# A change to a kernel

A Trainium2 kernel in raw Bass. Each change is traced through the code before it is run; then its result is given, and at the end why.

## The inputs

From the reference program:

~~~python
kernel_name = 'mk_xattn_ffn_d2_seqx_r4_0787e5'
~~~

The reference program's inputs, by name, type and shape:

~~~text
x: float32 [2, 1024, 256]
ctx_1024: float32 [2, 77, 256]
L0_xattn_Wq: float32 [256, 16, 64]
L0_xattn_Wk: float32 [256, 16, 64]
L0_xattn_Wv: float32 [256, 16, 64]
L0_xattn_scale_q: float32 [64]
L0_xattn_scale_k: float32 [64]
L0_xattn_Wo: float32 [16, 64, 256]
L0_xattn_bo: float32 [256]
L0_ffn_router_w: float32 [256, 8]
L0_ffn_w_in: float32 [8, 256, 256]
L0_ffn_b_in: float32 [8, 256]
L0_ffn_w_out: float32 [8, 256, 256]
L0_ffn_b_out: float32 [8, 256]
L1_xattn_W: float32 [256, 512]
L1_xattn_b: float32 [256]
L1_ffn_router_w: float32 [8, 256]
L1_ffn_router_b: float32 [8]
L1_ffn_w1: float32 [8, 1024, 256]
L1_ffn_b1: float32 [8, 1024]
L1_ffn_w2: float32 [8, 256, 1024]
L1_ffn_b2: float32 [8, 256]
~~~

## The kernel

This version passes the check below. Parts that the changes do not touch are left out, as marked.

~~~python
import math
from contextlib import ExitStack
import concourse.bass as bass
from concourse import mybir
F32, F16, I32, U32 = mybir.dt.float32, mybir.dt.float16, mybir.dt.int32, mybir.dt.uint32
ALU = mybir.AluOpType
ACT = mybir.ActivationFunctionType
AX = mybir.AxisListType
P = 128
RSQRT_SEED = 0x5F3759DF
def product(shape):
    r = 1
    for n in shape:
        r *= n
    return r
def carve(region, at, shape, dt):
    size = 2 if dt == F16 else 4
    end = at + product(shape) * size
    v = region[:, at // 4:(end + 3) // 4]
    if dt != F32:
        v = v.bitcast(dt)
    if len(shape) > 1:
        names = [f"d{n}" for n in range(len(shape))]
        v = v.rearrange(f"p ({' '.join(names)}) -> p {' '.join(names)}", **dict(zip(names[1:], shape[1:])))
    return v, end
class LayerNorm:
    def __init__(self, n, sem, region, at, ps, D):
        self.n, self.ps = n, ps
        self.full32, at = carve(region, at, [2, D], F32)
        self.rows, at = carve(region, at, [2, 2 * D], F16)
        self.xT, at = carve(region, at, [2, 2 * D // P, P], F16)
# ... lines 32 to 41 left out
def build(nc, x, ctx_t, wq, wk, wv, scale_q, scale_k, wo, bo, rw0, w_in0, b_in0, w_out0, b_out0,
          cw1_t, cw2_t, cb, rw1_t, rb1, w1_t, b1, w2_t, b2, out):
    T, D = x.shape
    DC = D // P
    NT = T // P
    NB = 2
    L = ctx_t.shape[1] // NB
    DH = scale_q.shape[0]
    HE = wq.shape[1]
    NH = HE // DH
    NP = NH // 2
    PW = 2 * L
    NS = NH * L
    KC = math.ceil(NS / P)
    E = rw0.shape[1]
    H0, H1 = w_in0.shape[2], w1_t.shape[2]
    SW = 2 * P
    NSLOT = (2 * T + E * (SW - 1)) // SW
    NQ = 2 * NSLOT
    WS = 64.0
    PS = 1024.0
    LN_EPS, RMS_EPS = 1e-5, 1e-6
    CH = 1024
    NEG = -3.0e38
    VW_FIRST = 12
    VW_STEP = 4
    AHEAD = 2
    RING = 4
    with ExitStack() as ctx:
        def sb(name, shape, dt):
            return ctx.enter_context(nc.sbuf_tensor(name, shape, dt))
        sems = {}
        def sem(name):
            if name not in sems:
                sems[name] = ctx.enter_context(nc.semaphore(name))
            return sems[name]
        W1R = sb("w1_region", [P, 16384], F32)
        W2R = sb("w2_region", [P, 16384], F32)
        WBR = sb("wb_region", [P, 8192], F32)
        X = sb("x_res", [P, NT, D], F32)
        SLR = sb("slot_region", [P, 4096], F32)
        STG = sb("staging", [P, 2, CH], F32)
        w1s, _ = carve(W1R, 0, [E * 2 * DC * H1], F16)
        w2s, _ = carve(W2R, 0, [E * 2 * (H1 // P) * D], F16)
        wb_in, at = carve(WBR, 0, [E * 2 * DC * H0], F16)
        wb_out, at = carve(WBR, at, [E * 2 * (H0 // P) * D], F16)
        PSUM = ctx.enter_context(nc.psum_tensor("banks", [P, 8, 512], F32))
        bank = [PSUM[:, i, :] for i in range(8)]
        def half(k, n):
            return bank[k][:, 256 * n:256 * n + 256].bitcast(F16).rearrange("p (a b) -> p a b", b=P)
        zt, at = carve(W1R, 0, [NP, NB, 2 * P + PW], F32)
        pb2, at = carve(W1R, at, [KC * P], F32)
        vwf, at = carve(W1R, at, [2, D], F32)
# ... lines 95 to 97 left out
        ctx_s, at = carve(W1R, ln1.end, [DC, NB * L], F32)
        cw2, at = carve(W1R, at, [DC, D], F32)
        cmb, at = carve(W1R, at, [DC, NB, P], F32)
        cmean, at = carve(W1R, at, [DC, NB], F32)
        route0, _ = carve(W1R, ln1.end, [1600], F32)
        assert at <= 65536
        wk_s, at = carve(WBR, 0, [DC, HE], F32)
        wv_s, at = carve(WBR, at, [DC, HE], F32)
        wo_s, at = carve(WBR, at, [NP, D], F32)
        assert at <= 32768
        wq_h, at = carve(W2R, 0, [DC, HE], F16)
        wq_l, at = carve(W2R, at, [DC, HE], F16)
        kbh, at = carve(W2R, at, [NP, NB, 2, L], F16)
        kbl, at = carve(W2R, at, [NP, NB, 2, L], F16)
        vw, at = carve(W2R, at, [NB, KC, 2, D], F16)
        qsq, at = carve(W2R, at, [NP, P], F32)
        pb01, at = carve(W2R, at, [2, KC * P], F32)
        qh, at = carve(W2R, at, [NP, P], F16)
        ql, at = carve(W2R, at, [NP, P], F16)
        pth_at = at
        pth, at = carve(W2R, at, [KC, P], F16)
        ptl, at = carve(W2R, at, [KC, P], F16)
        bo_row, at = carve(W2R, at, [D], F32)
        ident_f, at = carve(W2R, at, [P], F32)
        heads2, at = carve(W2R, at, [P], F32)
# ... lines 123 to 128 left out
        before = sb("before", [P, P], F32)
# ... lines 130 to 148 left out
        gates = sb("gates", [P, 2, NT], F32)
        slots = sb("slots", [P, NT, 2], U32)
        index = sb("index", [P, NQ], U32)
        expert = sb("expert", [P, 2, NSLOT], I32)
        rows_dram = nc.dram_tensor("normed_rows", [T, 2 * D], F16).ap()
        y_dram = nc.dram_tensor("sorted_y", [NQ * P, D], F32).ap()
# ... lines 155 to 160 left out
        PRE = len(chunks)
# ... lines 162 to 167 left out
        B_CH = len(chunks)
# ... lines 169 to 179 left out
        NCH = len(chunks)
        A_CH = 16
        LATE = 2 * (per // CH)
        def staged(k):
            hi = chunks[k][1]
            v = STG[:, k % 2, 0:product(hi.shape[1:])]
            if len(hi.shape) == 3:
                v = v.rearrange("p (a b) -> p a b", a=hi.shape[1])
            return v
        moes = []
        for layer, (H, wa, wb, b_s) in enumerate(((H0, wb_in, wb_out, b_in0_s), (H1, w1s, w2s, b1_s))):
            m = Moe()
            m.H, m.HC, m.wa, m.wb, m.b = H, H // P, wa, wb, b_s
            m.HH = m.HC // 2
            m.rows, at = carve(SLR, 0, [RING, 2, 2 * D], F16)
            m.xT, at = carve(SLR, at, [2, 2 * DC, SW], F16)
            m.y, at = carve(SLR, at, [2, 2, D], F32)
            if layer == 0:
                m.g, at = carve(W1R, 65536 - 8192, [2, m.HH, SW], F32)
                m.hh, at = carve(W1R, at, [2, m.HC, SW], F16)
# ... lines 200 to 206 left out
                assert at <= 32768
            moes.append(m)
        NG_BUF = 3
        yg, at = carve(WBR, 0, [NG_BUF, 2, D], F32)
        ln2 = LayerNorm(2, sem, WBR, at, half(0, 0), D)
        ln3 = LayerNorm(3, sem, WBR, ln2.end, half(1, 0), D)
        route1, at = carve(SLR, 0, [1600], F32)
        onehot1, at = carve(SLR, at, [2 * NT, P], F16)
        assert ln3.end <= 24576 and at <= 16384
        yg1, _ = carve(WBR, 0, [8, 2, D], F32)
        routes = [route0, route1]
        onehots = [onehot0, onehot1]
        GP = 4
        groups = [(a, min(a + GP, KC)) for a in range(0, KC, GP)]
        NG = len(groups)
        score_banks = PSUM[:, 3:6, 0:6 * L].rearrange("p b (h k) -> p b h k", k=L)
        SSQ = bank[5][:, 320:320 + NH]
        LOG = bank[5][:, 400:400 + E]
        q_ps = PSUM[:, 1:3, :].rearrange("p b (j t) -> p (b j) t", t=P)
        o_ps = bank[0][:, 0:D]
        c_ps = bank[6][:, 0:D]
        FULL = NP // 3
        LAST = slice(FULL * 6, NH)
        def hidden(m, a):
            return PSUM[:, 1 + 2 * a:3 + 2 * a, :].rearrange("p b (c t) -> p (b c) t", t=SW)[:, 0:m.HH, :]
        block = ctx.enter_context(nc.Block())
        @block.sync
        def _(sp):
            def load(dst, src, name):
                sp.dma_start(dst, src).then_inc(sem(name), 16)
            def stage(k):
                if k >= 2:
                    sp.wait_ge(sem(f"chunk_lo{k % 2}"), k // 2)
                loaded = sem(f"chunk_loaded{k % 2}")
                src = chunks[k][0]
                if src is None:
                    n = DC * E
                    for layer, w in enumerate((rw0, rw1_t)):
                        sp.dma_start(STG[:, k % 2, layer * n:(layer + 1) * n].rearrange("p (c e) -> p c e", c=DC),
                                     w.rearrange("(c p) e -> p c e", p=P)).then_inc(
                            loaded if layer else sem("router_loaded"), 16)
                    return
                dst = STG[:, k % 2, 0:product(src.shape[1:])]
                if len(src.shape) == 3:
                    dst = dst.rearrange("p (a b) -> p a b", a=src.shape[1])
                if len(src.shape) == 4:
                    dst = dst.rearrange("p (e a b) -> p e a b", e=src.shape[1], a=src.shape[2])
                    sp.dma_start(dst[:, 0], src[:, 0]).then_inc(sem(f"chunk_part{k % 2}"), 16)
                    sp.dma_start(dst[:, 1], src[:, 1]).then_inc(loaded, 16)
                    return
                sp.dma_start(dst, src).then_inc(loaded, 16)
# ... lines 258 to 283 left out
            def keep_rows(o, i):
                sp.wait_ge(o.lo, i + 1)
                sp.dma_start(rows_v[i], o.rows[:, i % 2, :]).then_inc(sem(f"rows_kept{o.n}_{i % 2}"), 16)
# ... lines 287 to 291 left out
            yv = y_dram.rearrange("(j a p) d -> j p a d", a=2, p=P)
            def keep_y(layer, j):
                sp.wait_ge(sem(f"y_ready{layer}"), j + 1)
                sp.dma_start(yv[j], moes[layer].y[:, j % 2]).then_inc(sem(f"y_kept{layer}_{j % 2}"), 16)
            sp.wait_ge(sem("routed"), 1)
            load(moes[0].b2, b_out0.partition_broadcast(P), "b2_loaded0")
            for j in range(NSLOT + 3):
                if PRE + A_CH + 2 + j < NCH - LATE + 2:
                    stage(PRE + A_CH + 2 + j)
                if j >= 3:
                    keep_y(0, j - 3)
            for k in range(NCH - LATE + 2, NCH):
                stage(k)
            load(moes[1].b2, b2.partition_broadcast(P), "b2_loaded1")
            for i in range(NT):
                keep_rows(ln3, i)
            for j in range(NSLOT):
# ... lines 309 to 315 left out
        def _(pool):
            g = nc.gpsimd
            chain = [0]
            def link(ins):
                chain[0] += 1
                ins.then_inc(sem("pool_chain"), 1)
                pool.wait_ge(sem("pool_chain"), chain[0])
# ... lines 323 to 346 left out
            g.iota(iota_r[:, :], pattern=[[1, P]], base=0, channel_multiplier=0,
                   allow_small_or_imprecise_dtypes=True).then_inc(sem("consts_ready"), 1)
            def split_lo(k):
                pool.wait_ge(sem("chunk_scaled"), k // 2 + 1)
                g.tensor_tensor(chunks[k][2], staged(k), chunks[k][1], ALU.subtract).then_inc(sem("chunk_lo0"), 1)
            def vw_lo(n):
                pool.wait_ge(sem("vw_hi"), n + 1)
                g.tensor_tensor(vw[:, n // KC, n % KC, 1, :], vwf[:, n % 2, :], vw[:, n // KC, n % KC, 0, :],
                                ALU.subtract).then_inc(sem("vw_ready"), 1)
            def norm(o, i):
                pool.wait_ge(o.var, i + 1)
                r = rv[:, o.n, i % 2, :]
                link(g.tensor_tensor(r[:, 0:1], mv[:, o.n, i % 2, 1:2], neghalf[:, :], ALU.pow))
                link(g.tensor_scalar(r[:, 1:2], mv[:, o.n, i % 2, 0:1], -1.0, 1.0, ALU.mult, ALU.mult))
                if i >= 2:
                    pool.wait_ge(o.lo, i - 1)
                g.tensor_scalar(o.full32[:, i % 2, :], X[:, i, :], r[:, 1:2], r[:, 0:1], ALU.add, ALU.mult).then_inc(
                    o.full, 1)
            def rstd(o, i):
                pool.wait_ge(o.var, i + 1)
                if i >= 2:
                    pool.wait_ge(o.full, i - 1)
                r = rv[:, o.n, i % 2, :]
                link(g.tensor_tensor(r[:, 0:1], mv[:, o.n, i % 2, 1:2], neghalf[:, :], ALU.pow))
                g.tensor_scalar(r[:, 1:2], mv[:, o.n, i % 2, 0:1], r[:, 0:1], -1.0, ALU.mult, ALU.mult).then_inc(o.rstd, 1)
            def q_rms(i):
                pool.wait_ge(sem("q_ms"), i + 1)
                v = rq[:, i % 2, :]
                link(g.tensor_tensor(v, v, neghalf[:, 0:1].to_broadcast([P, NH]), ALU.pow))
            def p_rows(i):
                return pb[i % 3][:, 0:NS].rearrange("p (h k) -> p h k", k=L)
            def scale_scores(i):
                pool.wait_ge(sem("scores_shifted"), i + 1)
                g.tensor_tensor(p_rows(i), p_rows(i), rq[:, i % 2, :, None].to_broadcast([P, NH, L]),
                                ALU.mult).then_inc(sem("scores_scaled"), 1)
            def norm_weights(i):
                pool.wait_ge(sem("row_sums"), i + 1)
                g.tensor_tensor(p_rows(i), p_rows(i), rs[:, :, None].to_broadcast([P, NH, L]),
                                ALU.mult).then_inc(sem("weights_ready"), 1)
# ... lines 386 to 403 left out
            def gather_rows(layer, j):
                m = moes[layer]
                for a in range(2):
                    if j >= RING:
                        pool.wait_ge(sem(f"slot_tr{layer}"), j - RING + 1)
                    q = 2 * j + a
                    g.indirect_dma_start(
                        out=m.rows[:, j % RING, a, :], out_offset=None, in_=rows_dram,
                        in_offset=bass.IndirectOffsetOnAxis(ap=index[:, q:q + 1], axis=0)).then_inc(
                        sem(f"rows_gathered{layer}_{j % RING}"), 16)
            def slot_rows(layer):
                pool.wait_ge(sem("routed"), layer + 1)
# ... lines 416 to 428 left out
            def gather_y(layer, i, ring):
                n = ring.shape[1]
                for c in range(2):
                    if i >= n:
                        pool.wait_ge(sem(f"y_used{layer}"), 2 * (i - n) + c + 1)
                    g.indirect_dma_start(
                        out=ring[:, i % n, c, :], out_offset=None, in_=y_dram,
                        in_offset=bass.IndirectOffsetOnAxis(ap=slots[:, i, c:c + 1], axis=0)).then_inc(
                        sem(f"y_gathered{layer}_{i % n}"), 16)
# ... lines 438 to 452 left out
        def _(act):
            s_ = nc.scalar
            def split_hi(k):
                act.wait_ge(sem(f"chunk_loaded{k % 2}"), 16 * (k // 2 + 1))
                if chunks[k][0] is None:
                    act.wait_ge(sem("router_loaded"), 16)
                elif len(chunks[k][0].shape) == 4:
                    n = sum(1 for c in range(k % 2, k + 1, 2) if chunks[c][0] is not None and len(chunks[c][0].shape) == 4)
                    act.wait_ge(sem(f"chunk_part{k % 2}"), 16 * n)
                s_.activation(chunks[k][1], staged(k), ACT.Copy, scale=WS).then_inc(sem(f"chunk_hi{k % 2}"), 1)
                if k % 2 == 0:
                    act.wait_ge(sem("chunk_hi0"), k // 2 + 1)
                    s_.activation(staged(k), staged(k), ACT.Copy, scale=WS).then_inc(sem("chunk_scaled"), 1)
# ... lines 466 to 477 left out
            def k_hi():
                act.wait_ge(sem("k_normed"), 1)
                act.wait_ge(sem("kb_zeroed"), 1)
                for h in range(2):
                    rows = slice(h * DH, (h + 1) * DH)
                    s_.activation(kbh[rows, :, :, h, :], kf[rows].rearrange("p j (b k) -> p j b k", b=NB),
                                  ACT.Copy).then_inc(sem("kb_hi"), 1)
            def vw_hi(n):
                act.wait_ge(sem("vw_done"), n + 1)
                if n >= 2:
                    act.wait_ge(sem("vw_ready"), n - 1)
                s_.activation(vwf[:, n % 2, :], bank[6 + n % 2][:, 0:D], ACT.Copy, scale=WS)
                s_.activation(vw[:, n // KC, n % KC, 0, :], bank[6 + n % 2][:, 0:D], ACT.Copy, scale=WS).then_inc(
                    sem("vw_hi"), 1)
            def norm(o, i):
                act.wait_ge(o.rstd, i + 1)
                if i >= 2:
                    act.wait_ge(o.lo, i - 1)
                r = rv[:, o.n, i % 2, :]
                s_.activation(o.full32[:, i % 2, :], X[:, i, :], ACT.Identity, bias=r[:, 1:2], scale=r[:, 0:1]).then_inc(
                    o.full, 1)
            def norm_hi(o, i):
                act.wait_ge(o.full, i + 1)
                if i >= 2:
                    act.wait_ge(o.tr, i - 1)
                    if o.n in (1, 3):
                        act.wait_ge(sem(f"rows_kept{o.n}_{i % 2}"), 16 * (i // 2))
                s_.activation(o.rows[:, i % 2, 0:D], o.full32[:, i % 2, :], ACT.Copy).then_inc(o.hi, 1)
            def columns(o, i, user):
                act.wait_ge(o.tr, i + 1)
                if i >= 2:
                    act.wait_ge(sem(user), i - 1)
                s_.activation(o.xT[:, i % 2], o.ps, ACT.Copy).then_inc(o.cols, 1)
            def q_hi(i):
                act.wait_ge(sem("q_done"), i + 1)
                if i >= 1:
                    act.wait_ge(sem("scores_done"), i)
                s_.activation(qh, q_ps, ACT.Copy).then_inc(sem("q_hi"), 1)
                if i >= 1:
                    act.wait_ge(sem("ssq_done"), i)
                s_.activation(qsq, q_ps, ACT.Square, scale=1.0 / WS).then_inc(sem("q_sq"), 1)
            def exp(i):
                act.wait_ge(sem("scores_scaled"), i + 1)
                v = pb[i % 3][:, 0:NS]
                s_.activation(v, v, ACT.Exp, scale=1.0 / (WS * WS)).then_inc(sem("exp_done"), 1)
            def pt_hi(i, n):
                a, b = groups[n]
                act.wait_ge(sem("weights_tr"), NG * i + n + 1)
                if i >= 1:
                    act.wait_ge(sem("attn_done"), i)
                s_.activation(pth[:, a:b, :], bank[6 + (NG * i + n) % 2][:, 0:(b - a) * P].rearrange(
                    "p (c t) -> p c t", t=P), ACT.Copy).then_inc(sem("pt_hi"), 1)
            for n in range(VW_FIRST):
                vw_hi(n)
# ... lines 532 to 558 left out
                    split_hi(PRE + s - 6)
            def route(layer):
                act.wait_ge(sem("route_shift"), layer + 1)
                r = routes[layer]
                s_.activation(r[:, 0:NT * E], r[:, 0:NT * E], ACT.Exp).then_inc(sem("route_exp"), 1)
                s_.activation(r[:, 1152:1152 + NT], r[:, 1152:1152 + NT], ACT.Exp).then_inc(sem("route_exp"), 1)
            def gelu(layer, j, a):
                m = moes[layer]
                v = m.g[:, a]
                act.wait_ge(sem(f"h_biased{layer}"), 2 * j + a + 1)
                s_.activation(v, v, ACT.Gelu_apprx_tanh).then_inc(sem(f"gelu{layer}"), 1)
                act.wait_ge(sem(f"gelu{layer}"), 2 * j + a + 1)
                if j >= 2:
                    act.wait_ge(sem(f"slot_y{layer}"), j - 1)
                s_.activation(m.hh[:, j % 2, a * m.HH:(a + 1) * m.HH, :], v, ACT.Copy).then_inc(sem(f"h_hi{layer}"), 1)
            route(0)
            act.wait_ge(sem("routed"), 1)
            for s in range(NSLOT + 1):
                if s >= 1:
                    gelu(0, s - 1, 0)
                    gelu(0, s - 1, 1)
                if s < NSLOT and PRE + A_CH + s < NCH - LATE:
                    split_hi(PRE + A_CH + s)
            late = list(range(NCH - LATE, NCH))
            act.wait_ge(sem("y_ready0"), NSLOT)
            for s in range(NT + 7):
                if 0 <= s - 3 < NT:
                    columns(ln2, s - 3, "linear_done")
                if 0 <= s - 6 < NT:
                    columns(ln3, s - 6, "logits_done1")
# ... lines 589 to 592 left out
                    norm(ln3, s - 5)
                    norm_hi(ln3, s - 5)
                if s < len(late):
                    split_hi(late[s])
            route(1)
            for j in range(NSLOT):
                gelu(1, j, 0)
                gelu(1, j, 1)
        @block.vector
        def _(dve):
            v = nc.vector
            chain = [0]
            def link(ins):
                chain[0] += 1
                ins.then_inc(sem("dve_chain"), 1)
                dve.wait_ge(sem("dve_chain"), chain[0])
# ... lines 609 to 615 left out
            for j in range(NP):
                dve.wait_ge(sem("k_sq"), j + 1)
                v.tensor_copy(kf[:, j, :], bank[3 + j % 2][:, 0:NB * L]).then_inc(sem("k_copied"), 1)
                dve.wait_ge(sem("k_ssq"), j + 1)
                v.tensor_scalar(ksq[:, j, :], bank[5][:, 0:NB * L], 1.0 / DH, RMS_EPS, ALU.mult, ALU.add).then_inc(
                    sem("k_ms"), 1)
            def stats(o, i):
                link(v.bn_stats(st6[:, o.n, :], X[:, i, :]))
                if i >= 2:
                    dve.wait_ge(o.full, i - 1)
                link(v.bn_aggr(mv[:, o.n, i % 2, :], st6[:, o.n, :]))
                v.tensor_scalar_add(mv[:, o.n, i % 2, 1:2], mv[:, o.n, i % 2, 1:2], LN_EPS).then_inc(o.var, 1)
# ... lines 628 to 643 left out
            for b in range(NB):
                dve.wait_ge(sem("mean_done"), b + 1)
                dve.wait_ge(sem("cb_loaded"), 32)
                v.tensor_tensor(ctx_bias[:, b, :], bank[3 + b][:, 0:D], ctx_bias[:, b, :], ALU.add).then_inc(
                    sem("ctx_bias_ready"), 1)
            def k_lo():
                for h in range(2):
                    dve.wait_ge(sem("kb_hi"), h + 1)
                    rows = slice(h * DH, (h + 1) * DH)
                    v.tensor_tensor(kbl[rows, :, :, h, :], kf[rows].rearrange("p j (b k) -> p j b k", b=NB),
                                    kbh[rows, :, :, h, :], ALU.subtract).then_inc(sem("kb_ready"), 1)
            def split_lo(k):
                dve.wait_ge(sem("chunk_hi1"), k // 2 + 1)
                v.scalar_tensor_tensor(out=chunks[k][2], in0=staged(k), scalar=WS, in1=chunks[k][1],
                                       op0=ALU.mult, op1=ALU.subtract).then_inc(sem("chunk_lo1"), 1)
            def norm_lo(o, i):
                dve.wait_ge(o.hi, i + 1)
                r = o.rows[:, i % 2, :]
                v.tensor_tensor(r[:, D:2 * D], o.full32[:, i % 2, :], r[:, 0:D], ALU.subtract).then_inc(o.lo, 1)
            def q_ms(i):
                dve.wait_ge(sem("ssq_done"), i + 1)
                if i >= 6:
                    dve.wait_ge(sem("logits_done0"), i - 5)
                if i >= 2:
                    dve.wait_ge(sem("scores_scaled"), i - 1)
                v.tensor_scalar(rq[:, i % 2, :], SSQ, 1.0 / DH, RMS_EPS, ALU.mult, ALU.add).then_inc(sem("q_ms"), 1)
# ... lines 670 to 685 left out
            def sums(i):
                dve.wait_ge(sem("exp_done"), i + 1)
                if i >= 1:
                    dve.wait_ge(sem("weights_ready"), i)
                link(v.tensor_reduce(rs[:, :], pb[i % 3][:, 0:NS].rearrange("p (h k) -> p h k", k=L), axis=AX.X,
                                     op=ALU.add))
                link(v.reciprocal(rs[:, :], rs[:, :]))
                v.tensor_scalar(rs[:, :], rs[:, :], PS, None, ALU.mult).then_inc(sem("row_sums"), 1)
            def pt_lo(i, n):
                a, b = groups[n]
                dve.wait_ge(sem("pt_hi"), NG * i + n + 1)
                v.tensor_tensor(ptl[:, a:b, :], bank[6 + (NG * i + n) % 2][:, 0:(b - a) * P].rearrange(
                    "p (c t) -> p c t", t=P), pth[:, a:b, :], ALU.subtract).then_inc(sem("pt_lo"), 1)
            def q_lo(i):
                dve.wait_ge(sem("q_sq"), i + 1)
                v.tensor_tensor(ql, q_ps, qh, ALU.subtract).then_inc(sem("q_lo"), 1)
            def add_attn(i):
                dve.wait_ge(sem("attn_done"), i + 1)
                dve.wait_ge(ln0.full, i + 1)
                v.scalar_tensor_tensor(out=X[:, i, :], in0=o_ps, scalar=1.0 / (WS * PS), in1=X[:, i, :],
                                       op0=ALU.mult, op1=ALU.add).then_inc(sem("attn_added"), 1)
                dve.wait_ge(sem("attn_added"), i + 1)
            def logits(layer, i):
                dve.wait_ge(sem(f"logits_done{layer}"), i + 1)
                if layer == 0:
                    v.tensor_scalar(lg[:, i, :], LOG, 1.0 / WS, None, ALU.mult).then_inc(sem("logits_read0"), 1)
                else:
                    if i == 0:
                        dve.wait_ge(sem("rb_loaded"), 16)
                    v.scalar_tensor_tensor(out=lg[:, i, :], in0=LOG, scalar=1.0 / WS, in1=rbb[:, :],
                                           op0=ALU.mult, op1=ALU.add).then_inc(sem("logits_read1"), 1)
# ... lines 717 to 752 left out
            def route(layer):
                r = routes[layer]
                def cut(n):
                    return r[:, n * P:n * P + NT * E]
                def te(a):
                    return a.rearrange("p (t e) -> p t e", e=E)
                def et(a):
                    return a.rearrange("p (e t) -> p e t", e=E)
# ... lines 761 to 769 left out
                for c, m in enumerate((m1, m2)):
# ... lines 771 to 775 left out
                    if c == 0:
                        link(v.scalar_tensor_tensor(out=te(masked), in0=te(oh[0]), scalar=NEG, in1=cur,
                                                    op0=ALU.mult, op1=ALU.add))
                        cur = te(masked)
                v.tensor_tensor(hot, oh[0], oh[1], ALU.add).then_inc(sem("hot"), 1)
                link(v.tensor_tensor(te(ex), lg[:, :, :], m1[:, :, None].to_broadcast([P, NT, E]), ALU.subtract))
                v.tensor_tensor(m2, m2, m1, ALU.subtract).then_inc(sem("route_shift"), 1)
                dve.wait_ge(sem("counts_done"), layer + 1)
                link(v.tensor_copy(et(tot), bank[7][:, 128:128 + NT * E].rearrange("p (t e) -> p e t", e=E)))
# ... lines 785 to 798 left out
                                            op1=ALU.subtract))
                link(v.tensor_tensor(masked, incl, tot, ALU.subtract))
                link(v.tensor_tensor(et(masked), et(masked), base[:, :, None].to_broadcast([P, E, NT]), ALU.add))
                pos = cand
                link(v.tensor_tensor(te(pos), bank[7][:, 256:256 + NT * E].rearrange("p (t e) -> p t e", e=E),
                                     masked.rearrange("p (e t) -> p t e", e=E), ALU.add))
                for c in range(2):
                    link(v.tensor_tensor(hot, oh[c], pos, ALU.mult))
                    link(v.tensor_reduce(best, te(hot), axis=AX.X, op=ALU.add))
                    link(v.tensor_copy(slots[:, :, c], best))
                rr, qq, num = (r[:, k:k + 2 * NT] for k in (1280, 1312, 1344))
                sv = slots[:, :, :].rearrange("p t c -> p (t c)")
                link(v.tensor_scalar(hot[:, 0:2 * NT].bitcast(U32), sv, P - 1, None, ALU.bitwise_and))
                link(v.tensor_scalar(tot[:, 0:2 * NT].bitcast(U32), sv, P.bit_length() - 1, None, ALU.logical_shift_right))
                link(v.tensor_copy(rr, hot[:, 0:2 * NT].bitcast(U32)))
                link(v.tensor_copy(qq, tot[:, 0:2 * NT].bitcast(U32)))
                v.tensor_tensor(onehots[layer], iota_r[:, None, :].to_broadcast([P, 2 * NT, P]),
# ... lines 816 to 819 left out
                link(v.tensor_copy(num.rearrange("p (t c) -> p t c", c=2), iota_t[:, :, None].to_broadcast([P, NT, 2])))
                v.tensor_tensor(at_q, at_q, num[:, :, None].to_broadcast([P, 2 * NT, NQ]), ALU.mult).then_inc(
                    sem("places"), 1)
                ge_e = r[:, 1376:1376 + NSLOT * (E - 1)].rearrange("p (s e) -> p s e", e=E - 1)
                link(v.tensor_tensor(ge_e, iota_r[:, 0:NSLOT, None].to_broadcast([P, NSLOT, E - 1]),
                                     tend[:, None, 0:E - 1].to_broadcast([P, NSLOT, E - 1]), ALU.is_ge))
                es = r[:, 1540:1540 + NSLOT]
                link(v.tensor_reduce(es, ge_e, axis=AX.X, op=ALU.add))
                link(v.tensor_copy(expert[:, 0, :], es))
                link(v.tensor_scalar(expert[:, 1, :], es, float(2 * DC * moes[layer].H), None, ALU.mult))
                dve.wait_ge(sem("route_exp"), 2 * layer + 2)
                link(v.tensor_reduce(best, te(ex), axis=AX.X, op=ALU.add))
                link(v.reciprocal(gates[:, 0, :], best))
                link(v.tensor_tensor(gates[:, 1, :], gates[:, 0, :], m2, ALU.mult))
                dve.wait_ge(sem("tokens_done"), layer + 1)
                v.tensor_copy(index[:, :], bank[6][:, 0:NQ]).then_inc(sem("routed"), 1)
            def slot_cols(layer, j):
                m = moes[layer]
                dve.wait_ge(sem(f"slot_tr{layer}"), j + 1)
                if j >= 2:
                    dve.wait_ge(sem(f"slot_h{layer}"), 2 * (j - 1))
                v.tensor_copy(m.xT[:, j % 2], bank[7 * (j % 2)].bitcast(F16).rearrange("p (c t) -> p c t", t=SW)).then_inc(
                    sem(f"slot_cols{layer}"), 1)
            def slot_bias(layer, j, a):
                m = moes[layer]
                if a == 0:
                    expert_of[j] = dve.value_load(expert[0:1, 0, j:j + 1], min_val=0, max_val=E - 1)
                dve.wait_ge(sem(f"slot_h{layer}"), 2 * j + a + 1)
                if j >= 1:
                    dve.wait_ge(sem(f"h_lo{layer}"), 2 * j + a - 1)
                bias = m.b[:, bass.ds(expert_of[j] * m.HC + a * m.HH, m.HH)]
                v.scalar_tensor_tensor(out=m.g[:, a], in0=hidden(m, a), scalar=1.0 / WS,
                                       in1=bias[:, :, None].to_broadcast([P, m.HH, SW]),
                                       op0=ALU.mult, op1=ALU.add).then_inc(sem(f"h_biased{layer}"), 1)
            def slot_lo(layer, j, a):
                m = moes[layer]
                dve.wait_ge(sem(f"h_hi{layer}"), 2 * j + a + 1)
                c = slice(a * m.HH, (a + 1) * m.HH)
                v.tensor_tensor(m.hl[:, j % 2, c, :], m.g[:, a], m.hh[:, j % 2, c, :], ALU.subtract).then_inc(
                    sem(f"h_lo{layer}"), 1)
            def slot_out(layer, j):
                m = moes[layer]
                dve.wait_ge(sem(f"slot_y{layer}"), j + 1)
                if j >= 2:
                    dve.wait_ge(sem(f"y_kept{layer}_{j % 2}"), 16 * (j // 2))
                b2 = m.b2[:, bass.ds(expert_of[j] * D, D)]
                v.scalar_tensor_tensor(out=m.y[:, j % 2], in0=PSUM[:, 5:7, 0:D], scalar=1.0 / WS,
                                       in1=b2[:, None, :].to_broadcast([P, 2, D]),
                                       op0=ALU.mult, op1=ALU.add).then_inc(sem(f"y_ready{layer}"), 1)
            expert_of = {}
            def slots_of(layer):
                dve.wait_ge(sem("b_in0_loaded" if layer == 0 else "b1_loaded"), 16)
                dve.wait_ge(sem(f"b2_loaded{layer}"), 16)
                for s in range(NSLOT + 3):
                    if 0 <= s - 3 < NSLOT:
                        slot_out(layer, s - 3)
                    if s < NSLOT:
                        slot_cols(layer, s)
                    if 0 <= s - 1 < NSLOT:
                        slot_bias(layer, s - 1, 0)
                        slot_bias(layer, s - 1, 1)
                        k = PRE + A_CH + s - 1
                        if layer == 0 and k < NCH - LATE and k % 2:
                            split_lo(k)
                        slot_lo(layer, s - 1, 0)
                        slot_lo(layer, s - 1, 1)
            def combine(layer, i, ring):
                n = ring.shape[1]
                dve.wait_ge(sem(f"y_gathered{layer}_{i % n}"), 32 * (i // n + 1))
                for c in range(2):
                    if c:
                        dve.wait_ge(sem(f"y_used{layer}"), 2 * i + 1)
                    v.scalar_tensor_tensor(out=X[:, i, :], in0=ring[:, i % n, c, :], scalar=gates[:, c, i:i + 1],
                                           in1=X[:, i, :], op0=ALU.mult, op1=ALU.add).then_inc(sem(f"y_used{layer}"), 1)
                dve.wait_ge(sem(f"y_used{layer}"), 2 * i + 2)
            def add_linear(i):
                dve.wait_ge(ln2.full, i + 1)
                link(v.tensor_tensor(X[:, i, :], X[:, i, :], ctx_bias[:, i // (NT // NB), :], ALU.add))
                dve.wait_ge(sem("linear_done"), i + 1)
                v.scalar_tensor_tensor(out=X[:, i, :], in0=c_ps, scalar=1.0 / WS, in1=X[:, i, :],
                                       op0=ALU.mult, op1=ALU.add).then_inc(sem("linear_added"), 1)
                dve.wait_ge(sem("linear_added"), i + 1)
            route(0)
# ... lines 903 to 925 left out
        def _(pe):
            t = nc.tensor
            def mm(o, a, b, start, stop):
                return t.matmul(o, a, b, start=start, stop=stop)
            def three(o, ah, al, bh, bl, first, last):
                mm(o, ah, bh, first, False)
                mm(o, ah, bl, False, False)
                return mm(o, al, bh, False, last)
# ... lines 934 to 980 left out
            def transposed(o, i):
                pe.wait_ge(o.lo, i + 1)
                if i >= 1:
                    pe.wait_ge(o.cols, i)
                for c in range(2 * DC):
                    last = t.transpose(o.ps[:, c, :], o.rows[:, i % 2, c * P:(c + 1) * P], ident_h[:, :])
                last.then_inc(o.tr, 1)
# ... lines 988 to 1017 left out
            def q_squares(i):
                pe.wait_ge(sem("q_sq"), i + 1)
                for j in range(NP):
                    last = mm(SSQ[:, 2 * j:2 * j + 2], qsq[:, j, :], heads2[:, 0:DH + 1:DH], True, True)
                last.then_inc(sem("ssq_done"), 1)
            def weights_t(i, n):
                if n == 0:
                    pe.wait_ge(sem("weights_ready"), i + 1)
                if i == 0 and n == 0:
                    pe.wait_ge(sem("vw_ready"), NB * KC)
                if NG * i + n >= 2:
                    pe.wait_ge(sem("pt_lo"), NG * i + n - 1)
                a, b = groups[n]
                for c in range(a, b):
                    last = t.transpose(bank[6 + (NG * i + n) % 2][:, (c - a) * P:(c - a + 1) * P],
                                       pb[i % 3][:, c * P:(c + 1) * P], ident_f)
                last.then_inc(sem("weights_tr"), 1)
            def attn(i):
                pe.wait_ge(sem("pt_lo"), NG * (i + 1))
                pe.wait_ge(ln0.cols, min(NT, i + 5))
                if i >= 2:
                    pe.wait_ge(ln1.cols, i - 1)
                if i >= 1:
                    pe.wait_ge(sem("attn_added"), i)
                b = i // (NT // NB)
                for c in range(KC):
                    last = three(o_ps, pth[:, c, :], ptl[:, c, :], vw[:, b, c, 0, :], vw[:, b, c, 1, :],
                                 c == 0, c == KC - 1)
                last.then_inc(sem("attn_done"), 1)
# ... lines 1047 to 1090 left out
            def route(layer):
                r = routes[layer]
                hot = r[:, 5 * P:5 * P + NT * E]
                pe.wait_ge(sem("hot"), layer + 1)
                if layer == 0:
                    pe.wait_ge(sem("pt_lo"), NG * NT)
                mm(bank[7][:, 128:128 + NT * E], ones[:, :], hot, True, True)
                mm(bank[7][:, 256:256 + NT * E], before[:, :], hot, True, True).then_inc(sem("counts_done"), 1)
                pe.wait_ge(sem("places"), layer + 1)
                at_q = r[:, 128:128 + NT * NQ].bitcast(F16).rearrange("p (n q) -> p n q", q=NQ)
                for n in range(2 * NT):
                    last = mm(bank[6][:, 0:NQ], onehots[layer][:, n, :], at_q[:, n, :], n == 0, n == 2 * NT - 1)
                last.then_inc(sem("tokens_done"), 1)
            weights_at = {}
            def slot_tr(layer, j):
                m = moes[layer]
                pe.wait_ge(sem(f"rows_gathered{layer}_{j % RING}"), 32 * (j // RING + 1))
                if j >= 2:
                    pe.wait_ge(sem(f"slot_cols{layer}"), j - 1)
                cols = bank[7 * (j % 2)].bitcast(F16).rearrange("p (c t) -> p c t", t=SW)
                for a in range(2):
                    for c in range(2 * DC):
                        last = t.transpose(cols[:, c, a * P:(a + 1) * P], m.rows[:, j % RING, a, c * P:(c + 1) * P],
                                           ident_h[:, :])
                last.then_inc(sem(f"slot_tr{layer}"), 1)
            def slot_up(layer, j):
                m = moes[layer]
                per = DC * m.H
                e = weights_at[j]
                pe.wait_ge(sem(f"slot_cols{layer}"), j + 1)
                xT = m.xT[:, j % 2]
                for a in range(2):
                    if j >= 1:
                        pe.wait_ge(sem(f"h_biased{layer}"), 2 * j + a - 1)
                    ps = hidden(m, a)
                    for hc in range(m.HH):
                        for dc in range(DC):
                            o = dc * m.H + (a * m.HH + hc) * P
                            last = three(ps[:, hc, :], m.wa[:, bass.ds(e + o, P)], m.wa[:, bass.ds(e + (per + o), P)],
                                         xT[:, dc, :], xT[:, DC + dc, :], dc == 0, dc == DC - 1)
                    last.then_inc(sem(f"slot_h{layer}"), 1)
            def slot_down(layer, j):
                m = moes[layer]
                per = DC * m.H
                e = weights_at[j]
                pe.wait_ge(sem(f"h_lo{layer}"), 2 * (j + 1))
                if j >= 1:
                    pe.wait_ge(sem(f"y_ready{layer}"), j)
                for hc in range(m.HC):
                    wh = m.wb[:, bass.ds(e + hc * D, D)]
                    wl = m.wb[:, bass.ds(e + (per + hc * D), D)]
                    for a in range(2):
                        c = slice(a * P, (a + 1) * P)
                        last = three(bank[5 + a][:, 0:D], m.hh[:, j % 2, hc, c], m.hl[:, j % 2, hc, c], wh, wl,
                                     hc == 0, hc == m.HC - 1)
                last.then_inc(sem(f"slot_y{layer}"), 1)
            def slots_of(layer):
                m = moes[layer]
                pe.wait_ge(sem("routed"), layer + 1)
                n = B_CH if layer == 0 else NCH
                pe.wait_ge(sem("chunk_lo0"), n // 2)
                pe.wait_ge(sem("chunk_lo1"), n // 2)
                for s in range(NSLOT + 2):
                    if s < NSLOT:
                        weights_at[s] = pe.value_load(expert[0:1, 1, s:s + 1], min_val=0, max_val=(E - 1) * 2 * DC * m.H)
                        slot_tr(layer, s)
                    if 0 <= s - 1 < NSLOT:
                        slot_up(layer, s - 1)
                    if 0 <= s - 2 < NSLOT:
                        slot_down(layer, s - 2)
            def linear(i):
                pe.wait_ge(ln2.cols, i + 1)
                if i >= 1:
                    pe.wait_ge(sem("linear_added"), i)
                xT = ln2.xT[:, i % 2]
                for dc in range(DC):
                    last = three(c_ps, xT[:, dc, :], xT[:, DC + dc, :], wc[:, 0, dc, :], wc[:, 1, dc, :],
                                 dc == 0, dc == DC - 1)
                last.then_inc(sem("linear_done"), 1)
# ... lines 1170 to 1182 left out
def kernel(**inputs):
# ... lines 1184 to 1187 left out
    D = a["x"].shape[-1]
    P_ = 128
    E = a["L0_ffn_b_in"].shape[0]
    def per_part(b):
        return b.reshape(E, -1, P_).transpose(2, 0, 1).reshape(P_, -1)
# ... lines 1193 to 1219 left out
    args = [nc.dram_tensor(k, v.shape, mybir.dt.from_np(v.dtype), kind="ExternalInput").ap() for k, v in arrays.items()]
    out = nc.dram_tensor("out", arrays["x"].shape, F32, kind="ExternalOutput").ap()
# ... lines 1222 to 1225 left out
~~~

## The check

Each version is built for the chip and then run in the instruction-level simulator with its race detector on. The run must end, and the outputs must be finite and agree with the reference within bounds. A version can fail by a data race, a semaphore race, a deadlock, NaN or inf, wrong values, a read of memory that it has not written, or a refusal by the build. The simulator fills memory that was never written with NaN and refuses most reads of bytes that still belong to an earlier tile.

## Change 1, to the kernel above

~~~diff
--- before.py
+++ after.py
@@ -190,7 +190,9 @@
         for layer, (H, wa, wb, b_s) in enumerate(((H0, wb_in, wb_out, b_in0_s), (H1, w1s, w2s, b1_s))):
             m = Moe()
             m.H, m.HC, m.wa, m.wb, m.b = H, H // P, wa, wb, b_s
-            m.HH = m.HC // 2
+            m.PARTS = 1 if layer == 0 else 2
+            m.HH = m.HC // m.PARTS
+            m.LAG = 2 - layer
             m.rows, at = carve(SLR, 0, [RING, 2, 2 * D], F16)
             m.xT, at = carve(SLR, at, [2, 2 * DC, SW], F16)
             m.y, at = carve(SLR, at, [2, 2, D], F32)
@@ -227,8 +229,9 @@
         c_ps = bank[6][:, 0:D]
         FULL = NP // 3
         LAST = slice(FULL * 6, NH)
-        def hidden(m, a):
-            return PSUM[:, 1 + 2 * a:3 + 2 * a, :].rearrange("p b (c t) -> p (b c) t", t=SW)[:, 0:m.HH, :]
+        def hidden(m, u):
+            b = 1 + 2 * (u % 2)
+            return PSUM[:, b:b + 2, :].rearrange("p b (c t) -> p (b c) t", t=SW)[:, 0:m.HH, :]
         block = ctx.enter_context(nc.Block())
         @block.sync
         def _(sp):
@@ -295,11 +298,11 @@
                 sp.dma_start(yv[j], moes[layer].y[:, j % 2]).then_inc(sem(f"y_kept{layer}_{j % 2}"), 16)
             sp.wait_ge(sem("routed"), 1)
             load(moes[0].b2, b_out0.partition_broadcast(P), "b2_loaded0")
-            for j in range(NSLOT + 3):
+            for j in range(NSLOT + 4):
                 if PRE + A_CH + 2 + j < NCH - LATE + 2:
                     stage(PRE + A_CH + 2 + j)
-                if j >= 3:
-                    keep_y(0, j - 3)
+                if j >= 4:
+                    keep_y(0, j - 4)
             for k in range(NCH - LATE + 2, NCH):
                 stage(k)
             load(moes[1].b2, b2.partition_broadcast(P), "b2_loaded1")
@@ -562,23 +565,25 @@
                 r = routes[layer]
                 s_.activation(r[:, 0:NT * E], r[:, 0:NT * E], ACT.Exp).then_inc(sem("route_exp"), 1)
                 s_.activation(r[:, 1152:1152 + NT], r[:, 1152:1152 + NT], ACT.Exp).then_inc(sem("route_exp"), 1)
-            def gelu(layer, j, a):
+            def gelu(layer, j):
                 m = moes[layer]
-                v = m.g[:, a]
-                act.wait_ge(sem(f"h_biased{layer}"), 2 * j + a + 1)
-                s_.activation(v, v, ACT.Gelu_apprx_tanh).then_inc(sem(f"gelu{layer}"), 1)
-                act.wait_ge(sem(f"gelu{layer}"), 2 * j + a + 1)
-                if j >= 2:
-                    act.wait_ge(sem(f"slot_y{layer}"), j - 1)
-                s_.activation(m.hh[:, j % 2, a * m.HH:(a + 1) * m.HH, :], v, ACT.Copy).then_inc(sem(f"h_hi{layer}"), 1)
+                for a in range(m.PARTS):
+                    u = m.PARTS * j + a
+                    v = m.g[:, u % 2]
+                    act.wait_ge(sem(f"h_biased{layer}"), u + 1)
+                    s_.activation(v, v, ACT.Gelu_apprx_tanh).then_inc(sem(f"gelu{layer}"), 1)
+                    act.wait_ge(sem(f"gelu{layer}"), u + 1)
+                    if j >= 2:
+                        act.wait_ge(sem(f"slot_y{layer}"), j - 1)
+                    s_.activation(m.hh[:, j % 2, a * m.HH:(a + 1) * m.HH, :], v, ACT.Copy).then_inc(
+                        sem(f"h_hi{layer}"), 1)
             route(0)
             act.wait_ge(sem("routed"), 1)
             for s in range(NSLOT + 1):
-                if s >= 1:
-                    gelu(0, s - 1, 0)
-                    gelu(0, s - 1, 1)
                 if s < NSLOT and PRE + A_CH + s < NCH - LATE:
                     split_hi(PRE + A_CH + s)
+                if s >= 1:
+                    gelu(0, s - 1)
             late = list(range(NCH - LATE, NCH))
             act.wait_ge(sem("y_ready0"), NSLOT)
             for s in range(NT + 7):
@@ -596,8 +601,7 @@
                     split_hi(late[s])
             route(1)
             for j in range(NSLOT):
-                gelu(1, j, 0)
-                gelu(1, j, 1)
+                gelu(1, j)
         @block.vector
         def _(dve):
             v = nc.vector
@@ -802,11 +806,12 @@
                 pos = cand
                 link(v.tensor_tensor(te(pos), bank[7][:, 256:256 + NT * E].rearrange("p (t e) -> p t e", e=E),
                                      masked.rearrange("p (e t) -> p t e", e=E), ALU.add))
-                for c in range(2):
-                    link(v.tensor_tensor(hot, oh[c], pos, ALU.mult))
-                    link(v.tensor_reduce(best, te(hot), axis=AX.X, op=ALU.add))
-                    link(v.tensor_copy(slots[:, :, c], best))
-                rr, qq, num = (r[:, k:k + 2 * NT] for k in (1280, 1312, 1344))
+                both = r[:, P:3 * P].rearrange("p (c n) -> p c n", c=2)
+                link(v.tensor_tensor(both, both, pos[:, None, :].to_broadcast([P, 2, NT * E]), ALU.mult))
+                link(v.tensor_reduce(hot[:, 0:2 * NT].rearrange("p (c t) -> p c t", c=2),
+                                     both.rearrange("p c (t e) -> p c t e", e=E), axis=AX.X, op=ALU.add))
+                link(v.tensor_copy(slots[:, :, :], hot[:, 0:2 * NT].rearrange("p (c t) -> p t c", c=2)))
+                rr, qq, num = (r[:, k:k + NT].bitcast(F16) for k in (1280, 1312, 1344))
                 sv = slots[:, :, :].rearrange("p t c -> p (t c)")
                 link(v.tensor_scalar(hot[:, 0:2 * NT].bitcast(U32), sv, P - 1, None, ALU.bitwise_and))
                 link(v.tensor_scalar(tot[:, 0:2 * NT].bitcast(U32), sv, P.bit_length() - 1, None, ALU.logical_shift_right))
@@ -827,35 +832,37 @@
                 link(v.tensor_reduce(es, ge_e, axis=AX.X, op=ALU.add))
                 link(v.tensor_copy(expert[:, 0, :], es))
                 link(v.tensor_scalar(expert[:, 1, :], es, float(2 * DC * moes[layer].H), None, ALU.mult))
+                dve.wait_ge(sem("tokens_done"), layer + 1)
+                v.tensor_copy(index[:, :], bank[6][:, 0:NQ]).then_inc(sem("routed"), 1)
                 dve.wait_ge(sem("route_exp"), 2 * layer + 2)
                 link(v.tensor_reduce(best, te(ex), axis=AX.X, op=ALU.add))
                 link(v.reciprocal(gates[:, 0, :], best))
                 link(v.tensor_tensor(gates[:, 1, :], gates[:, 0, :], m2, ALU.mult))
-                dve.wait_ge(sem("tokens_done"), layer + 1)
-                v.tensor_copy(index[:, :], bank[6][:, 0:NQ]).then_inc(sem("routed"), 1)
             def slot_cols(layer, j):
                 m = moes[layer]
                 dve.wait_ge(sem(f"slot_tr{layer}"), j + 1)
                 if j >= 2:
-                    dve.wait_ge(sem(f"slot_h{layer}"), 2 * (j - 1))
+                    dve.wait_ge(sem(f"slot_h{layer}"), m.PARTS * (j - 1))
                 v.tensor_copy(m.xT[:, j % 2], bank[7 * (j % 2)].bitcast(F16).rearrange("p (c t) -> p c t", t=SW)).then_inc(
                     sem(f"slot_cols{layer}"), 1)
             def slot_bias(layer, j, a):
                 m = moes[layer]
+                u = m.PARTS * j + a
                 if a == 0:
                     expert_of[j] = dve.value_load(expert[0:1, 0, j:j + 1], min_val=0, max_val=E - 1)
-                dve.wait_ge(sem(f"slot_h{layer}"), 2 * j + a + 1)
-                if j >= 1:
-                    dve.wait_ge(sem(f"h_lo{layer}"), 2 * j + a - 1)
+                dve.wait_ge(sem(f"slot_h{layer}"), u + 1)
+                if u >= 2:
+                    dve.wait_ge(sem(f"h_lo{layer}"), u - 1)
                 bias = m.b[:, bass.ds(expert_of[j] * m.HC + a * m.HH, m.HH)]
-                v.scalar_tensor_tensor(out=m.g[:, a], in0=hidden(m, a), scalar=1.0 / WS,
+                v.scalar_tensor_tensor(out=m.g[:, u % 2], in0=hidden(m, u), scalar=1.0 / WS,
                                        in1=bias[:, :, None].to_broadcast([P, m.HH, SW]),
                                        op0=ALU.mult, op1=ALU.add).then_inc(sem(f"h_biased{layer}"), 1)
             def slot_lo(layer, j, a):
                 m = moes[layer]
-                dve.wait_ge(sem(f"h_hi{layer}"), 2 * j + a + 1)
+                u = m.PARTS * j + a
+                dve.wait_ge(sem(f"h_hi{layer}"), u + 1)
                 c = slice(a * m.HH, (a + 1) * m.HH)
-                v.tensor_tensor(m.hl[:, j % 2, c, :], m.g[:, a], m.hh[:, j % 2, c, :], ALU.subtract).then_inc(
+                v.tensor_tensor(m.hl[:, j % 2, c, :], m.g[:, u % 2], m.hh[:, j % 2, c, :], ALU.subtract).then_inc(
                     sem(f"h_lo{layer}"), 1)
             def slot_out(layer, j):
                 m = moes[layer]
@@ -870,19 +877,21 @@
             def slots_of(layer):
                 dve.wait_ge(sem("b_in0_loaded" if layer == 0 else "b1_loaded"), 16)
                 dve.wait_ge(sem(f"b2_loaded{layer}"), 16)
-                for s in range(NSLOT + 3):
-                    if 0 <= s - 3 < NSLOT:
-                        slot_out(layer, s - 3)
+                m = moes[layer]
+                for s in range(NSLOT + m.LAG + 2):
+                    if 0 <= s - m.LAG - 2 < NSLOT:
+                        slot_out(layer, s - m.LAG - 2)
                     if s < NSLOT:
                         slot_cols(layer, s)
-                    if 0 <= s - 1 < NSLOT:
-                        slot_bias(layer, s - 1, 0)
-                        slot_bias(layer, s - 1, 1)
-                        k = PRE + A_CH + s - 1
-                        if layer == 0 and k < NCH - LATE and k % 2:
-                            split_lo(k)
-                        slot_lo(layer, s - 1, 0)
-                        slot_lo(layer, s - 1, 1)
+                    for a in range(m.PARTS):
+                        if 0 <= s - 1 < NSLOT:
+                            slot_bias(layer, s - 1, a)
+                    for a in range(m.PARTS):
+                        if 0 <= s - m.LAG < NSLOT:
+                            slot_lo(layer, s - m.LAG, a)
+                    k = PRE + A_CH + s
+                    if layer == 0 and k < NCH - LATE and k % 2:
+                        split_lo(k)
             def combine(layer, i, ring):
                 n = ring.shape[1]
                 dve.wait_ge(sem(f"y_gathered{layer}_{i % n}"), 32 * (i // n + 1))
@@ -1119,10 +1128,11 @@
                 e = weights_at[j]
                 pe.wait_ge(sem(f"slot_cols{layer}"), j + 1)
                 xT = m.xT[:, j % 2]
-                for a in range(2):
-                    if j >= 1:
-                        pe.wait_ge(sem(f"h_biased{layer}"), 2 * j + a - 1)
-                    ps = hidden(m, a)
+                for a in range(m.PARTS):
+                    u = m.PARTS * j + a
+                    if u >= 2:
+                        pe.wait_ge(sem(f"h_biased{layer}"), u - 1)
+                    ps = hidden(m, u)
                     for hc in range(m.HH):
                         for dc in range(DC):
                             o = dc * m.H + (a * m.HH + hc) * P
@@ -1133,7 +1143,7 @@
                 m = moes[layer]
                 per = DC * m.H
                 e = weights_at[j]
-                pe.wait_ge(sem(f"h_lo{layer}"), 2 * (j + 1))
+                pe.wait_ge(sem(f"h_lo{layer}"), m.PARTS * (j + 1))
                 if j >= 1:
                     pe.wait_ge(sem(f"y_ready{layer}"), j)
                 for hc in range(m.HC):
@@ -1150,14 +1160,14 @@
                 n = B_CH if layer == 0 else NCH
                 pe.wait_ge(sem("chunk_lo0"), n // 2)
                 pe.wait_ge(sem("chunk_lo1"), n // 2)
-                for s in range(NSLOT + 2):
+                for s in range(NSLOT + m.LAG + 1):
                     if s < NSLOT:
                         weights_at[s] = pe.value_load(expert[0:1, 1, s:s + 1], min_val=0, max_val=(E - 1) * 2 * DC * m.H)
                         slot_tr(layer, s)
                     if 0 <= s - 1 < NSLOT:
                         slot_up(layer, s - 1)
-                    if 0 <= s - 2 < NSLOT:
-                        slot_down(layer, s - 2)
+                    if 0 <= s - m.LAG - 1 < NSLOT:
+                        slot_down(layer, s - m.LAG - 1)
             def linear(i):
                 pe.wait_ge(ln2.cols, i + 1)
                 if i >= 1:
~~~

### Trace

**Step 1. Hunks in order.**
- Moe setup: layer 0 gets `PARTS = 1`, `LAG = 2`; layer 1 gets `PARTS = 2`, `LAG = 1`. `HH` grows in layer 0, so `m.g` and the start of `m.hh` in W1R move.
- `hidden(m, u)`: banks 1-2 or 3-4, chosen by `u % 2`.
- SP: `keep_y(0, j - 4)`, over `NSLOT + 4` trips.
- ACT: `gelu(layer, j)` loops over parts, and `split_hi` now comes before gelu in a trip.
- DVE route: one product over `both`, one reduce, one copy to `slots`; `rr, qq, num` become F16; the `index` copy and the `routed` increment move ahead of the gate arithmetic.
- DVE slots: counts use `u`, `slot_lo` and `slot_out` use `LAG`, and `split_lo` uses `k = PRE + A_CH + s`.
- PE: `slot_up`, `slot_down` and `slots_of` use `PARTS` and `LAG`.

**Step 2. Sizes.** The 1024 F16 values of a bank split as `(c t)` with t = 256 give 2·DC = 4, so DC = 2 and D = 256. The spacing 1280, 1312, 1344, 1376 matches 2·NT = 32, so NT = 16 and T = 2048. `both` has 128 columns per c against `NT * E`, which fits E = 8. NSLOT = (4096 + 8·255)//256 = 23 and NQ = 46. `wb_in` plus `wb_out` take E·8·DC·H0 ≤ 32768 bytes, so H0 = 256, HC = 2 and HH goes from 1 to 2.

**Step 3. Does W1R still hold layer 0's buffers?** From 57344: `g` is 2·2·256·4 = 4096 bytes, to 61440. `hh` is 2·2·256·2 = 2048, to 63488. An `hl` of equal size, if it follows, ends at 65536 exactly. Its carve is left out; on this reading it fits.

**Step 4. PSUM in layer 0.** `hidden` covers 2·256 fp32, which is bank 1 for even u and bank 3 for odd u. Group hc = 1 opens after hc = 0 has ended; the Trainium skill's PSUM page says `first_mm` clears bits and not data, so the finished sums stay. `slot_up` for u = 2 waits `h_biased >= 1`, which is the read of bank 1 by u = 0. That closes reuse.

**Step 5. SBUF buffers in layer 0.** `slot_bias` at u = 2 writes `g[0]` after `h_lo >= 1`, the last reader of u = 0. `gelu` at j = 2 writes `hh[0]` after `slot_y >= 1`. `slot_lo(2)` waits for `h_hi >= 3`, which carries that same `slot_y`, so `hl[0]` is free. `slot_cols(2)` waits `slot_h >= 1`, so `xT[0]` is free too.

**Step 6. Can the deeper lag deadlock?**
- Trip 0: DVE does cols(0); an odd chunk's `split_lo` follows ACT's `split_hi` of the same trip.
- Trip 1: PE up(0); DVE bias(0); ACT gelu(0).
- Trip 2: DVE bias(1), then lo(0).
- Trip 3: PE down(0) waits `h_lo >= 1`, supplied in DVE trip 2.
- Trip 4: DVE out(0) waits `slot_y >= 1`.
- Middle, j = 10: gelu(10) needs `slot_y >= 9`, down(8) in PE trip 11. That needs lo(8) in DVE trip 10 and `y_ready >= 8`, out(7), at the head of DVE trip 11. Neither needs gelu(10).
- Last: down(22) in PE trip 25 and out(22) in DVE trip 26, inside ranges 26 and 27. SP keeps 22 at j = 26.

SP's stage at j waits for the `chunk_lo` of trip j, and out(j) needs the keep made at SP trip j + 2. No cycle appears in the printed lines; Pool's body is partly left out. Layer 1 counts are u = 2j + a as before, so they agree with the old ones.

**Step 7. Route values.** `both` is in place, element for element, and every instruction is linked. `hot` is overwritten after `counts_done`, so PE has read it. That `oh` lies at columns 128 to 383 is in left-out lines; columns P:3P fit. F16 holds remainders to 127, quotients below 46 and token numbers to 2047 exactly. `slots` receives hot as (t, c), the same layout as before.

**Step 8. What did `routed` protect?** Previously the increment was the last instruction of the DVE route. It now precedes `tensor_reduce(best, te(ex), ...)` and the product that reads `m2`. ACT's `route` shows where these lie: Exp runs over `r[:, 0:NT * E]` and `r[:, 1152:1152 + NT]`, so `ex` is columns 0-127 and `m2` is columns 1152-1167. Does anyone released by `routed` write them?

Layer 0: `route0` is in W1R, and ACT's first two `split_hi` after `routed` precede any gelu. From s = 2 on they follow gelu(0), which follows DVE's slot work. Whether chunks PRE+16 or PRE+17 cover `route0` is in left-out lines; so is the place of `b2` for layer 0. This stays open.

Layer 1: `route1, at = carve(SLR, 0, [1600], F32)` covers SLR bytes 0 to 6399. `m.rows, at = carve(SLR, 0, [RING, 2, 2 * D], F16)` covers bytes 0 to 8191 of the same region. `ex` is bytes 0-511, and `m.rows[:, 0, 0, :]` is bytes 0-1023. `m2` is bytes 4608-4671, inside ring slot 2 (4096-6143).

**Step 9. Is there another order between the two?** Pool's `slot_rows(1)` waits `routed >= 2`. `gather_rows(1, 0)` with j = 0 skips the `slot_tr` wait and issues an indirect DMA that writes bytes 0-1023; j = 2 also skips it and overwrites `m2`. DVE raises `routed` to 2 at the index copy, then waits only for `route_exp >= 4` and reads `ex`, then `m2`. The next DVE signal after the gate work is `slot_cols1`, which itself needs `slot_tr1` and therefore the gathers. So the printed signals cannot put the gate reads before the first gathers. A wait on the kept rows, if left-out Pool lines hold one, concerns `ln3` and comes before the route. `pool_chain` counts Pool's own work.

The first gather's DMA has about a microsecond before its first byte, so values may well survive. The access pair is still unordered: a DVE read of SLR against a DMA write of it.

**Step 10. Weighing.** The slot pipeline with the new lag, the PSUM banks and the compact route arithmetic hold on the printed lines. The early `routed` does not: in layer 1 it frees `route1` for the row gathers while `ex` and `m2` are still to be read. Layer 0 may have a like fault, unseen. The forecast is a data race reported by the detector.

Verdict before the run: it fails with a data race (chance of passing: 7 in 100).

### Result

The version failed with a data race.

~~~text
RaceCondition: Single-core race (core 0)
WRITE(slot_region) without proper synchronization with prior op READ(slot_region) which is DVE instruction #811, but this WRITE is only synchronized with DVE instructions through #810. The current op is SDMA packets on SWDGE queue 0 (qPoolDynamic) engines 0,1,2,3,4,5,6,7,8,9,10,11,12,13,14,15 (#78 on engine 0).
Prior Instruction I-5247 : DVE TensorReduce wait:S[route_exp]>=4 out=[dt.float32@slot_region_set+1088:[[4096, 128], [1, 16]]] in=[dt.float32@slot_region_set:[[4096, 128], [8, 16], [1, 8]]] op=AluOpType.add axis=AxisListType.X  update:S[dve_chain]++1
Current Instruction I-1281 :  PL DMACopy out=[dt.float16@slot_region_set:[[8192, 128], [1, 512]]] in=[dt.float16@normed_rows_set:[[512, 2048], [1, 512]], dt.uint32@index_set:[[46, 128], [1, 1]], R[Pool_last_index_1279]] queue=qPoolDynamic mode=Copy oob_is_err=True cce_op=AluOpType.bypass single_packet=False ant_dge_precooked=False  update:S[rows_gathered1_0]+=16
~~~

## Trying a fix

Steps 8 and 9 found it: DVE #811, `tensor_reduce(best, te(ex), ...)` behind `route_exp` >= 4, is unordered with DMA I-1281, the layer 1 gather; #810 is likely the index copy. Layer 1 needs `routed` after the gate reads; layer 0, without this overlay, can keep it early.

~~~diff
--- before.py
+++ after.py
@@ -833,10 +833,15 @@
                 link(v.tensor_copy(expert[:, 0, :], es))
                 link(v.tensor_scalar(expert[:, 1, :], es, float(2 * DC * moes[layer].H), None, ALU.mult))
-                dve.wait_ge(sem("tokens_done"), layer + 1)
-                v.tensor_copy(index[:, :], bank[6][:, 0:NQ]).then_inc(sem("routed"), 1)
+                def publish_index():
+                    dve.wait_ge(sem("tokens_done"), layer + 1)
+                    v.tensor_copy(index[:, :], bank[6][:, 0:NQ]).then_inc(sem("routed"), 1)
+                if layer == 0:
+                    publish_index()
                 dve.wait_ge(sem("route_exp"), 2 * layer + 2)
                 link(v.tensor_reduce(best, te(ex), axis=AX.X, op=ALU.add))
                 link(v.reciprocal(gates[:, 0, :], best))
                 link(v.tensor_tensor(gates[:, 1, :], gates[:, 0, :], m2, ALU.mult))
+                if layer == 1:
+                    publish_index()
             def slot_cols(layer, j):
                 m = moes[layer]
~~~

In layer 1 the reduce, the reciprocal and the product are each waited for through `dve_chain` before `routed` reaches 2, so every gather follows them. Counts and buffers stay the same, and `tokens_done` does not depend on the gates, so no cycle arises. Layer 0 keeps the early signal; the reported race lies in layer 1, which suggests layer 0 is clean, though the placement of `route0` against its chunks is unprinted. Values after the gather remain untested. Chance of passing: 86 in 100.

The patched version passed the check.

The run confirms that layer 1's gathers now follow its gate reads, and values agree with the reference; the patched version was not run on a chip. The patch cures the fault and gives up the early `routed` in layer 1 only. Keeping it early in layer 0 was partly a guess at left-out chunk addresses; the passing check reports no race there. Layer 0 keeps the order of change 1, so the order in layer 1 is all that the patch alters.

## Why change 1 failed

The deciding rule is the Trainium skill's: engines run independently, and only semaphores order them. Before the change the linked gate operations came first and the index copy last, so `routed` at 2 also meant that `route1` had been read and could be overwritten by the ring.

On a chip the gather could replace the exponentials or `m2` and spoil the gates. SWDGE's first byte takes about 1 µs, so a run may escape (not run).

The trace in hindsight. The forecast was right. Step 9 decided it, building on step 8. One line of step 1 is false in part: `m.g` does not move, since its carve still starts at 57344 and it only grows, while `m.hh` behind it moves. Step 3 has this right. Step 3 guessed the size of `hl`, and step 7 the place of `oh`; both rest on left-out lines. Step 8's layer 0 doubt is not settled by the message, since the chunk addresses are left out; the patched version keeps the early signal there and passed. The `m2` overlap of step 9, bytes 4608-4671 in ring slot 2, is not in the message; the bytes still overlap, but the patched version orders the gather after the read. Step 9 did not name `best`: the message puts it at column 1088, bytes 4352-4415, in ring slot 2 too, so the early `routed` also left the reduce's write and the reciprocal's read of it unordered with that gather. The patched version, which keeps the slot pipeline, supports step 6 in the simulator.

To carry over. When a semaphore increment is moved earlier past other instructions, list all the bytes that those instructions read or write. Check whether any engine or DMA released by it writes bytes that they read, or reads or writes bytes that they write, under the same name or through another carve of the region. Each such pair needs some other wait, or an explicit drain or barrier, that orders it, or the increment has to stay behind those instructions, or the two have to be carved at separate bytes.
